# A change to a kernel

A Trainium2 kernel in raw Bass. Each change is traced through the code before it is run; then its result is given, and at the end why.

## The inputs

From the reference program:

~~~python
kernel_name = 'mk_seq_postln_d2_jaxref_r8_158de6'
~~~

The reference program's inputs, by name, type and shape:

~~~text
L0_attn_x: float32 [2, 1024, 128]
L0_attn_W_attn: float32 [128, 384]
L0_attn_b_attn: float32 [384]
L0_attn_W_proj: float32 [128, 128]
L0_attn_b_proj: float32 [128]
L0_attn_score_gain: float32 []
L0_ffn_gate_w: float32 [16, 128]
L0_ffn_Wg: float32 [16, 512, 128]
L0_ffn_Wu: float32 [16, 512, 128]
L0_ffn_Wd: float32 [16, 128, 512]
L0_ffn_Sg: float32 [256, 128]
L0_ffn_Su: float32 [256, 128]
L0_ffn_Sd: float32 [128, 256]
L1_attn_W_dq: float32 [128, 32]
L1_attn_W_uq: float32 [32, 128]
L1_attn_W_dkv: float32 [128, 32]
L1_attn_W_uk: float32 [32, 128]
L1_attn_W_uv: float32 [32, 128]
L1_attn_W_o: float32 [128, 128]
L1_ffn_Wg: float32 [128, 8]
L1_ffn_W1: float32 [8, 128, 256]
L1_ffn_W3: float32 [8, 128, 256]
L1_ffn_W2: float32 [8, 256, 128]
~~~

## The kernel

This version passes the check below. Parts that the changes do not touch are left out, as marked.

~~~python
from contextlib import ExitStack
import concourse.bass as bass
from concourse import mybir
F32 = mybir.dt.float32
BF16 = mybir.dt.bfloat16
F16 = mybir.dt.float16
I32 = mybir.dt.int32
U32 = mybir.dt.uint32
ALU = mybir.AluOpType
ACT = mybir.ActivationFunctionType
AX = mybir.AxisListType
P = 128
B = 2
T = 1024
# ... lines 15 to 18 left out
HQ = 4
NQ = B * H // HQ
BANK = 512
REP = 3
ROWS = REP * REP * D
VW = 32
EPS_LN = 1e-5
STEPS = [(0,)] + [(kt, KT - kt) for kt in range(1, KT // 2)] + [(KT // 2,)]
NS = len(STEPS)
POOL_HEADS = [3, 2, 3, 2, 2]
def pieces(s):
    out, at = [], 0
    for kt in STEPS[s]:
        out.append((kt, at, T - kt * P))
        at += T - kt * P
    return out, at
def cut(lo, hi, edges):
    out, at = [], lo
    while at < hi:
        nxt = min(hi, ((at - edges) // BANK + 1) * BANK + edges)
        out.append((at, nxt))
        at = nxt
    return out
def score_cuts(s):
    return [(kt, a, b, kt * P + a - at) for kt, at, n in pieces(s)[0] for a, b in cut(at, at + n, 0)]
def value_cuts(s):
    return [(kt, at + qa - kt * P, qa, qb) for kt, at, n in pieces(s)[0] for qa, qb in cut(kt * P, T, 0)]
def spread(main, extra):
    out, done = [], 0
    for n, item in enumerate(main):
        out.append(item)
        upto = len(extra) * (n + 1) // len(main)
        out += extra[done:upto]
        done = upto
    return out + extra[done:]
TAIL = [(i, hh) for i in range(KT - 1) for hh in range(HQ)]
TAIL_AT = [len(TAIL) * s // NS for s in range(NS + 1)]
def step_jobs(s):
    return spread([("c", hh) for hh in range(HQ)], [("u", n) for n in range(TAIL_AT[s], TAIL_AT[s + 1])])
JOBS = [(s, kind, n) for s in range(NS) for kind, n in step_jobs(s)]
NJ = len(JOBS)
STEP_AT = [[job[0] for job in JOBS].index(s) for s in range(NS)] + [NJ]
# ... lines 61 to 63 left out
TURN_AT, HELD, EVAC_AT = STEP_AT[2] + (2 - STEP_AT[2]) % 3, 6, STEP_AT[1] + 4
# ... lines 65 to 78 left out
MROWS = ROWS + REP
# ... lines 80 to 92 left out
def build(nc, a, out):
    with ExitStack() as whole:
        def sem(name):
            return whole.enter_context(nc.semaphore(name))
        def dram(name, shape, dt):
            return nc.dram_tensor(name, shape, dt, kind="Internal").ap()
        def sb(name, shape, dt, scope=whole):
            return scope.enter_context(nc.sbuf_tensor(name, shape, dt))
# ... lines 101 to 105 left out
        causal_ps = [whole.enter_context(nc.psum_tensor(f"causal_ps{i}", [P, T], F32)) for i in range(2)]
        tail_ps = whole.enter_context(nc.psum_tensor("tail_ps", [P, T], F32))
        acc_ps = whole.enter_context(nc.psum_tensor("acc_ps", [P, T], F32))
        slots = [*causal_ps, tail_ps]
        banks = [t[:, h * BANK:(h + 1) * BANK] for t in (causal_ps[0], causal_ps[1], tail_ps, acc_ps)
                 for h in range(2)]
        X = sb("X", [P, NT, P], F32)
# ... lines 113 to 115 left out
        Z = sb("Z", [P, NT, P], F32)
# ... lines 117 to 119 left out
        eps_ln = sb("eps_ln", [P, 1], F32)
# ... lines 121 to 156 left out
        v_sb = sem("v_sb")
        v_ready = sem("v_ready")
# ... lines 159 to 184 left out
        S = sb("S", [P, NT, E0], F32, M)
# ... lines 186 to 216 left out
        is_e = sb("is_e", [P, 8], F32, M)
        picked = sb("picked", [P, 2, 8, 16], F32, M)
        lists = sb("lists", [P, 2, 16], F32, M)
        turned_l = sb("turned_l", [P, 2, 2, 16, 8], F32, M)
        idx = sb("idx", [P, E0, NH], I32, M)
        carrier = sb("carrier", [P, 1], F32, M)
        idx_in = sb("idx_in", [P, 4, NH], I32, M)
        idx_out = sb("idx_out", [P, 4, NH], I32, M)
        G = sb("G", [P, 4, NH, XW], F32, M)
        w_tok = sb("w_tok", [P, 4, NH], F32, M)
        GT = sb("GT", [P, 2, CAP], F32, M)
        wg = sb("wg", [P, 4, I0], F32, M)
        wu = sb("wu", [P, 4, I0], F32, M)
        wd = sb("wd", [P, 4, I0], F32, M)
        act_e = sb("act_e", [P, 4, CAP], F32, M)
        hid_e = sb("hid_e", [P, 2, 4, CAP], F32, M)
        out_e = sb("out_e", [P, 2, NH, P], F32, M)
        M.close()
        N = ExitStack()
        w_down = sb("w_down", [P, 2 * DC], F32, N)
        w_up = sb("w_up", [2 * DC, 2, P], F32, N)
        latent = sb("latent", [2 * DC, B * T], F32, N)
        QM = sb("QM", [P, 2, HQ, T], BF16, N)
        KM = sb("KM", [P, 2, HQ, T], BF16, N)
        QE = sb("QE", [P, 2, HQ, T], BF16, N)
        KE = sb("KE", [P, 2, HQ, T], BF16, N)
        EX = sb("EX", [P, 2, HQ, T], F32, N)
        Esb = sb("Esb", [P, T], F32, N)
        projE = EX[:, :, :, :].rearrange("p a h t -> p (a h t)").rearrange("p (m t) -> p m t", t=T)
        mx = sb("mx", [P, 2, HQ, 12], F32, N)
        mxt = sb("mxt", [P, HQ, KT], F32, N)
        mparts = sb("mparts", [HQ * KT, REP, P], BF16, N)
        mrest = sb("mrest", [HQ * KT, P], F32, N)
        mask = sb("mask", [P, P], BF16, N)
# ... lines 251 to 256 stand in the diff
        GG = sb("GG", [P, NT, E1], F32, F)
        rowF = sb("rowF", [P, 3, NT], F32, F)
        cmp_a = sb("cmp_a", [P, NT, E1, E1], F32, F)
        cmp_b = sb("cmp_b", [P, NT, E1, E1], F32, F)
        lower = sb("lower", [P, E1, E1], F32, F)
        rankF = sb("rankF", [P, NT, E1], F32, F)
        GW = sb("GW", [P, NT, E1], F32, F)
        WT = sb("WT", [P, E1, NT], F32, F)
        w1 = sb("w1", [P, 2, F1], F32, F)
        w3 = sb("w3", [P, 2, F1], F32, F)
        w2 = sb("w2", [P, 2, F1 // P, P], F32, F)
        act_f = sb("act_f", [P, 3, BANK], F32, F)
        hid_f = sb("hid_f", [P, 2, F1 // P, BANK], F32, F)
        F.close()
        ln_var = sem("ln_var")
        ln_std = sem("ln_std")
        ln_rec = sem("ln_rec")
        ln_stat = sem("ln_stat")
        ln_x = sem("ln_x")
        res_in = sem("res_in")
        yt_full = sem("yt_full")
        yt_sb = sem("yt_sb")
        out_full = sem("out_full")
        z_sb = sem("z_sb")
        xt_full = sem("xt_full")
        xt_sb = sem("xt_sb")
        moe_w_in = sem("moe_w_in")
        sh_up = sem("sh_up")
        sh_act = sem("sh_act")
        sh_hid = sem("sh_hid")
        sh_down = sem("sh_down")
        sh_sum = sem("sh_sum")
        sh_out = sem("sh_out")
        logits = sem("logits")
# ... lines 291 to 298 left out
        found = sem("found")
        thr_full = sem("thr_full")
        marked = sem("marked")
        ranked = sem("ranked")
        token_hot = sem("token_hot")
        listed = sem("listed")
        list_sb = sem("list_sb")
        idx_full = sem("idx_full")
        idx_sb = sem("idx_sb")
        masks_ready = sem("masks_ready")
        gathered = [sem(f"gathered{k}") for k in range(4)]
        weights = [sem(f"weights{k}") for k in range(4)]
        g_turned = sem("g_turned")
        g_sb = sem("g_sb")
        up_full = sem("up_full")
        gelu_done = sem("gelu_done")
        hid_done = sem("hid_done")
        down_full = sem("down_full")
        out_sb = sem("out_sb")
        idx_ready = sem("idx_ready")
        scattered = sem("scattered")
        z_in = [sem(f"z_in{n}") for n in range(CH)]
        w2_in = sem("w2_in")
        lat_full = sem("lat_full")
        lat_sb = sem("lat_sb")
        max_in = [sem(f"max_in{i}") for i in range(2)]
        exp_in = [sem(f"exp_in{i}") for i in range(2)]
        ones_set = sem("ones_set")
        max_full = sem("max_full")
        max_done = sem("max_done")
        mx_ready = sem("mx_ready")
        mx_full = sem("mx_full")
        m_sb = sem("m_sb")
        m_chain = sem("m_chain")
# ... lines 333 to 338 stand in the diff
        e_normed = sem("e_normed")
        e_chain = sem("e_chain")
        f_gate_in = sem("f_gate_in")
        f_logits = sem("f_logits")
        f_max = sem("f_max")
        f_exp = sem("f_exp")
        f_win = [sem(f"f_win{i}") for i in range(2)]
        f_up = sem("f_up")
        f_act = sem("f_act")
        f_hid = sem("f_hid")
        f_y = sem("f_y")
        f_acc = sem("f_acc")
        block = whole.enter_context(nc.Block())
        def at_least(eng, s, value):
            if not isinstance(value, int) or value > 0:
                eng.wait_ge(s, value)
        def maxima(par, n, scores, reduce, op, **how):
            hh, c = MAX[n]
            (o0, step, cnt), groups = MAX_JOBS[c]
            w = groups[0][2]
            return reduce(mx[:, par, hh, o0:o0 + step * (cnt - 1) + 1:step],
                          scores[:, 0:cnt * w].rearrange("p (c w) -> p c w", w=w), AX.X, op, **how)
        @block.sync
        def _(sp):
            sp.dma_start(w_attn[:, 0:2 * P], a["w_qk"]).then_inc(w_in, 16)
            sp.dma_start(w_attn[:, 2 * P:3 * P], a["w_v"]).then_inc(w_in, 16)
            sp.dma_start(XT[:, 0:T], a["xT"][:, 0:T]).then_inc(xT_in[0], 16)
            sp.dma_start(b_cols[:, :], a["b_cols"]).then_inc(w_in, 16)
            sp.dma_start(b_v[:, :], a["b_attn"][2 * P:3 * P].unsqueeze(0).broadcast_to([P, P])).then_inc(w_in, 16)
            sp.dma_start(w_proj[:, :], a["w_proj"]).then_inc(w_in, 16)
            sp.dma_start(YT[:, 0, 0:P], a["b_proj"].unsqueeze(0).broadcast_to([P, P])).then_inc(w_in, 16)
            sp.dma_start(gain[:, :], a["gain"].broadcast_to([P, 1])).then_inc(w_in, 16)
            sp.dma_start(XT[:, T:2 * T], a["xT"][:, T:2 * T]).then_inc(xT_in[1], 16)
            sp.dma_start(X[:, :, :], a["x"].rearrange("(i p) c -> p i c", p=P)).then_inc(x_in, 16)
# ... lines 373 to 404 left out
            with sp.Fori(0, NQ // 2 - 1) as j:
                sp.wait_ge(step_summed, (2 * j + 1) * NS)
                load_quad(j + 1, 0)
                sp.wait_ge(step_summed, (2 * j + 2) * NS)
# ... lines 409 to 430 left out
            with sp.Fori(0, E0 // 4 - 1) as j:
# ... lines 432 to 448 left out
            def load_exp(k, par):
                sp.wait_ge(m_out, 16 * (2 * k + par + 1))
                g = par * (NQ // B) + k
                load_stack(QE[:, par, :, :], KE[:, par, :, :], g, exp_in[par])
                sp.dma_start(QE[ROWS:MROWS, par, :, :].rearrange("r h t -> r (h t)"), quad_of(m_rows, 2 * k + par)
# ... lines 454 to 458 left out
            sp.wait_ge(ones_set, 1)
# ... lines 460 to 464 left out
            with sp.Fori(0, NQ // 2 - 2) as j:
                for par in range(2):
# ... lines 467 to 469 left out
                    sp.wait_ge(exp_summed, NS * (2 * j + 1 + par))
                    load_exp(j + 1, par)
            for par in range(2):
                store_max(NQ - 2 + par)
                sp.wait_ge(exp_summed, NS * (NQ - 3 + par))
# ... lines 475 to 484 left out
            with sp.Fori(0, E1 // 2 - 1) as j:
# ... lines 486 to 494 left out
        def _(pe):
            pe.wait_ge(w_in, 16 * 7)
            for m in range(2 * B):
# ... lines 498 to 501 left out
                for n in range(T // BANK):
                    mm = pe.matmul(causal_ps[m % 2][:, n * BANK:(n + 1) * BANK],
# ... lines 504 to 506 left out
                if m % 2:
                    at_least(pe, v_sb, b)
# ... lines 509 to 513 left out
            pe.wait_ge(v_sb, B)
            pe.wait_ge(consts, 2)
            def fill(g, par, j):
# ... lines 517 to 521 left out
            def causal(slot, par, s, hh):
                for kt, c0, c1, q0 in score_cuts(s):
                    mm = pe.matmul(slot[:, c0:c1], KS[0:ROWS, par, hh, kt * P:(kt + 1) * P],
                                   QS[0:ROWS, par, hh, q0:q0 + c1 - c0], start=True, stop=True)
                return mm
            def tail(slot, par, s, n):
                i, hh = TAIL[n]
                w = T - (i + 1) * P
                for c0, c1 in cut(0, w, 0):
                    mm = pe.matmul(slot[:, c0:c1], QS[0:ROWS, par, hh, i * P:(i + 1) * P],
                                   KS[0:ROWS, par, hh, (i + 1) * P + c0:(i + 1) * P + c1], start=True, stop=True)
                return mm
            def sums(g, par, s, powered):
                rp, cuts = (par + s) % 2, value_cuts(s)
                def group(k):
                    kt, c0, qa, qb = cuts[k]
                    if k == 0 and powered:
                        pe.wait_ge(fourth_pool, NS * g + s + 1)
                        pe.wait_ge(fourth_dve, NS * g + s + 1)
                        if s == 0:
                            pe.wait_ge(v_ready, g + 1)
# ... lines 543 to 546 left out
                    for hh in range(HQ):
                        src, w = (R4, VS[:, par, kt, hh * VW:(hh + 1) * VW]) if powered else (R1, sum_sel[:, :])
                        last = powered and kt == STEPS[-2 if qb <= BANK else -1][0]
                        mm = pe.matmul(acc_ps[hh * VW:(hh + 1) * VW, qa:qb], w,
                                       src[:, rp, hh, c0:c0 + qb - qa],
                                       start=(kt == 0 and not powered), stop=last, tile_position=(0, hh * VW))
# ... lines 553 to 561 left out
            def quad(g, k, par, first=False):
                pe.wait_ge(stack_in[par], 16 * STACK_DMAS * (k + 1))
                for s in range(NS):
                    early = [] if first and s < 2 else (
                        sums(g, par, s - 2, True) if s >= 2 else sums(g - 1, 1 - par, NS - 2 + s, True))
                    late = [] if s == 1 or (first and s == 0) else (
                        sums(g, par, s - 1, False) if s else sums(g - 1, 1 - par, NS - 1, False))
                    if s == 1:
                        late = sums(g, par, 0, False)
                    jobs = []
                    for j in range(STEP_AT[s], STEP_AT[s + 1]):
                        if j == TURN_AT and not first:
                            jobs.append(lambda: turn(g - 1))
                        jobs.append(lambda j=j: fill(g, par, j))
                    at = EVAC_AT - STEP_AT[s] + 2 if s == 1 else 4
                    for job in jobs[:2] + spread(jobs[2:4], early) + jobs[4:at] + spread(jobs[max(at, 4):], late):
                        job()
            quad(0, 0, 0, first=True)
            with pe.Fori(0, NQ // 2 - 1) as j:
# ... lines 581 to 583 left out
            for job in (sums(NQ - 1, 1, NS - 1, False) + sums(NQ - 1, 1, NS - 2, True)
                        + sums(NQ - 1, 1, NS - 1, True)):
# ... lines 586 to 627 left out
            pe.wait_ge(masks_ready, 3)
# ... lines 629 to 631 left out
            with pe.Fori(0, CH) as n:
# ... lines 633 to 645 left out
            with pe.Fori(3 * CH, ROUNDS) as r:
# ... lines 647 to 651 left out
            for c, flag in ((0, above), (1, equal)):
                pe.matmul(banks[2][:, c * 2 * P:(c + 1) * 2 * P], before_t[:, :],
                          flag[:, :, :].rearrange("p i e -> p (i e)"), start=True, stop=False, skip_group_check=True)
                for h in range(2):
# ... lines 656 to 660 left out
                    for n, (cnt, w) in enumerate(more):
                        mm = pe.matmul(banks[2][:, c * 2 * P + h * P:c * 2 * P + (h + 1) * P],
                                       cnt.broadcast_to([P, P]), w[:, :], start=False,
                                       stop=(h == 1 and n == len(more) - 1), skip_group_check=True)
# ... lines 665 to 724 left out
            with pe.Fori(1, E0 // 4 - 1) as j:
# ... lines 726 to 732 left out
            for m in range(2 * B):
# ... lines 734 to 736 left out
                for n in range(T // BANK):
                    mm = pe.matmul(causal_ps[m % 2][:, n * BANK:(n + 1) * BANK], w_up[r0:r0 + DC, 0, :],
                                   latent[r0:r0 + DC, b * T + n * BANK:b * T + (n + 1) * BANK], start=True, stop=True)
                mm.then_inc(proj_full, 1)
                if m % 2:
                    at_least(pe, v_sb, B + b if b else 0)
                    for i in range(KT):
                        mm = pe.matmul(tail_ps[:, i * P:(i + 1) * P], latent[DC:2 * DC, b * T + i * P:b * T + (i + 1) * P],
                                       w_up[DC:2 * DC, 1, :], start=True, stop=True)
                    mm.then_inc(v_full, 1)
            pe.wait_ge(rest_done, 2 * REP * B + 2 * (REP - 1) * (B - 1) + 2)
            pe.wait_ge(v_sb, 2 * B)
            def row_scores(slot, par, n):
                hh, c = MAX[n]
                at = 0
                for i, k0, w in MAX_JOBS[c][1]:
                    diag = k0 + w == (i + 1) * P
                    mm = pe.matmul(slot[:, at:at + w], QM[0:ROWS, par, hh, i * P:(i + 1) * P],
                                   KM[0:ROWS, par, hh, k0:k0 + w], start=True, stop=not diag, skip_group_check=True)
                    if diag:
                        mm = pe.matmul(slot[:, at + w - P:at + w], mask[:, :], identb[:, :],
                                       start=False, stop=True, skip_group_check=True)
                    at += w
                return mm
            def max_job(g, par, n):
                at_least(pe, max_done, len(MAX) * (g - 2) + n - 1)
                if n < 2:
                    at_least(pe, m_sb, g)
                    at_least(pe, e_normed, g - 2)
                row_scores(tail_ps[:, n % 2 * BANK:(n % 2 + 1) * BANK], par, n).then_inc(max_full, 1)
            def first_job(g, i):
                i += len(MAX) * g
                at_least(pe, first_max, i - 5)
                row_scores(banks[i % 6], g, i % len(MAX)).then_inc(first_full, 1)
                if i == len(MAX) + FIRST_TURN - 1:
                    turn_max(0, acc_ps)
            def turn_max(g, slot=tail_ps):
                pe.wait_ge(mx_ready, g + 1)
                pe.transpose(slot[0:HQ * KT, 0:P], mxt[:, :, :], ident[:, :]).then_inc(mx_full, 1)
            def exp_scores(g, par, s, hh):
                cuts = score_cuts(s)
                def one(n):
                    kt, c0, c1, q0 = cuts[n]
# ... lines 780 to 790 stand in the diff
            def exp_sums(g, par, s):
                rp, cuts = (par + s) % 2, value_cuts(s)
# ... lines 793 to 799 stand in the diff
                    for hh in range(HQ):
                        mm = pe.matmul(acc_ps[hh * VW:(hh + 1) * VW, qa:qb], VS[:, par, kt, hh * VW:(hh + 1) * VW],
                                       EX[:, rp, hh, c0:c0 + qb - qa], start=(kt == 0),
                                       stop=(kt == STEPS[-2 if qb <= BANK else -1][0]), tile_position=(0, hh * VW))
                    if k == len(cuts) - 1:
                        mm.then_inc(exp_summed, 1)
                return [(2 * (qb - qa), lambda k=k: group(k)) for k, (_, _, qa, qb) in enumerate(cuts)]
            def turn_exp(g):
                pe.wait_ge(e_out, g + 1)
                for i in range(KT):
                    mm = pe.transpose(tail_ps[:, i * P:(i + 1) * P], Esb[:, i * P:(i + 1) * P], ident[:, :])
                mm.then_inc(e_turned, 1)
            def run_all(jobs):
                for _, job in jobs:
                    job()
            def among(jobs, extra):
                out, done, passed, total = [], 0, 0, sum(w for w, _ in jobs)
                for w, job in jobs:
                    while done < len(extra) and passed + w / 2 >= total * (done + 0.5) / len(extra):
                        out.append(extra[done])
                        done += 1
                    out.append((w, job))
                    passed += w
                return out + extra[done:]
            def max_part(g, par, s):
                return [(0, lambda n=n: max_job(g, par, n)) for n in range(MAX_AT[s], MAX_AT[s + 1])]
            pe.wait_ge(masks_ready, 5)
            for g in range(2):
                pe.wait_ge(max_in[g], 16 * STACK_DMAS)
                for i in range(len(MAX)):
                    first_job(g, i)
            pe.wait_ge(first_max, 2 * len(MAX))
            def exp_quad(g, k, par, with_max, first=False, turn_maxima=True):
                pe.wait_ge(exp_in[par], 16 * (STACK_DMAS + 1) * (k + 1))
                if with_max:
                    pe.wait_ge(max_in[par], 16 * STACK_DMAS * (k + 2))
                for hh in range(2):
                    run_all(exp_scores(g, par, 0, hh))
                if first:
                    turn_max(1, acc_ps)
                    pe.wait_ge(m_sb, 2)
                else:
                    if turn_maxima:
                        turn_max(g + 1)
                    run_all(exp_sums(g - 1, 1 - par, NS - 1))
                run_all(exp_scores(g, par, 0, 2))
                if not first:
                    pe.wait_ge(m_sb, g + 2 if turn_maxima else NQ)
                    at_least(pe, e_normed, g - 1)
                    turn_exp(g - 1)
# ... lines 850 to 856 stand in the diff
            with pe.Fori(1, NQ // 2 - 1) as j:
                exp_quad(2 * j, j, 0, True)
                exp_quad(2 * j + 1, j, 1, True)
            exp_quad(NQ - 2, NQ // 2 - 1, 0, False)
            exp_quad(NQ - 1, NQ // 2 - 1, 1, False, turn_maxima=False)
            run_all(exp_sums(NQ - 1, 1, NS - 1))
            pe.wait_ge(e_normed, NQ - 1)
            turn_exp(NQ - 1)
            project(1)
            pe.wait_ge(f_gate_in, 16)
            turn_x(2, lambda n: route(n, gate1, E1, f_logits))
            pe.wait_ge(f_max, 1)
            KF = F1 // P
            def ffn_up(e, k, n, first):
                for m in range(KF):
                    c = CH * KF * e + KF * n + m
                    ring = (KF * n + m) % 2
                    if not (first and n == 0):
                        pe.wait_ge(f_hid, c - 1)
                    for w, o in ((w1, 0), (w3, 1)):
                        mm = pe.matmul(banks[2 * ring + o], w[:, k, m * P:(m + 1) * P],
                                       XT[:, n * BANK:(n + 1) * BANK], start=True, stop=True)
                    mm.then_inc(f_up, 1)
            def ffn_down(e, k, n, first):
                pe.wait_ge(f_hid, CH * KF * e + KF * (n + 1))
                if not (first and n < 2):
                    pe.wait_ge(f_acc, CH * e + n - 1)
                for i in range(CT):
                    for m in range(KF):
                        mm = pe.matmul(banks[4 + n % 2][:, i * P:(i + 1) * P], hid_f[:, n % 2, m, i * P:(i + 1) * P],
                                       w2[:, k, m, :], start=(m == 0), stop=(m == KF - 1))
                mm.then_inc(f_y, 1)
            def ffn_two(e, kk, first):
                for k in range(2):
# ... lines 891 to 898 left out
            with pe.Fori(1, E1 // 2) as j:
                ffn_two(2 * j, j, False)
        @block.scalar
        def _(act):
            def rests(layer, b, n, m):
                return 2 * REP * b + 2 * n + m + 1 if layer == 0 else 2 * REP * B + 2 * (REP - 1) * b + 2 * (n - 1) + m + 1
            def cut_parts(layer, values):
                for b in range(B):
                    for n in range(REP):
                        for m in range(2):
# ... lines 909 to 913 left out
                            src = causal_ps[m][:, :] if layer and n == 0 else values[:, 2 * b + m, :]
                            act.activation(pt[:, m, n, :], src, ACT.Copy).then_inc(part_done, 1)
            cut_parts(0, proj)
            def drain(g, par, j):
# ... lines 918 to 920 left out
                if (kind, n) == ("c", 0):
                    at_least(act, relu_summed, NS * g + s - 1)
                    at_least(act, square_done, 2 * (NS * g + s - 1))
# ... lines 924 to 927 left out
            def keep(slot, par, s, hh):
                rp, width = (par + s) % 2, pieces(s)[1]
# ... lines 930 to 934 left out
            def evacuate(g):
                act.wait_ge(step_summed, NS * (g + 1))
# ... lines 937 to 945 left out
            with act.Fori(1, NQ // 2) as j:
# ... lines 947 to 954 left out
            def deviation(layer, n):
                act.wait_ge(ln_var, CH * layer + n + 1)
                act.activation(spread_sb[:, 0, n * CT:(n + 1) * CT], mean_var[:, n * CT:(n + 1) * CT, 1], ACT.Sqrt,
                               bias=eps_ln[:, 0:1]).then_inc(ln_std, 1)
# ... lines 959 to 971 left out
            with act.Fori(0, CH) as n:
# ... lines 973 to 975 left out
            act.wait_ge(masks_ready, 4)
# ... lines 977 to 988 left out
            with act.Fori(1, E0 // 4) as j:
# ... lines 990 to 996 left out
            def exps_of(g, par, s, hh):
                rp, width = (par + s) % 2, pieces(s)[1]
                act.wait_ge(exp_full, HQ * NS * g + HQ * s + hh + 1)
                if hh == 0:
                    at_least(act, exp_summed, NS * g + s - 1)
                act.activation(EX[:, rp, hh, 0:width], causal_ps[hh % 2][:, 0:width], ACT.Exp,
                               scale=float(D) ** -0.5).then_inc(exp_done, 1)
            def exp_evacuate(g):
                act.wait_ge(exp_summed, NS * (g + 1))
                at_least(act, e_turned, g)
                act.activation(Esb[:, :], acc_ps[:, :], ACT.Copy).then_inc(e_out, 1)
            def exp_quad(g, par, first=False):
                for s in range(NS):
# ... lines 1010 to 1015 left out
            with act.Fori(1, NQ // 2 - 1) as j:
# ... lines 1017 to 1033 left out
            with act.Fori(1, E1) as e:
# ... lines 1035 to 1038 left out
        def _(dve):
            chained = [0]
            def link(ins):
                ins.then_inc(dve_chain, 1)
                chained[0] += 1
                dve.wait_ge(dve_chain, chained[0])
            dve.memset(eps_ln[:, :], EPS_LN)
# ... lines 1046 to 1051 left out
            link(dve.tensor_scalar(gain_tmp[:, :], gain[:, :], 0.0, 2.0, ALU.is_ge, ALU.mult))
            dve.tensor_scalar(gain_sign[:, :], gain_tmp[:, :], -1.0, None, ALU.add)
# ... lines 1054 to 1061 left out
            for b in range(B):
                q, k = proj[:, 2 * b, :], proj[:, 2 * b + 1, :]
                dve.wait_ge(proj_full, 2 * b + 1)
                dve.tensor_scalar(q, causal_ps[0][:, :], b_cols[:, 0:1], gain_sign[:, :],
                                  ALU.add, ALU.mult).then_inc(rest_done, 1)
                dve.wait_ge(proj_full, 2 * b + 2)
                link(dve.tensor_scalar(k, causal_ps[1][:, :], b_cols[:, 1:2], 0.0, ALU.add, ALU.add,
# ... lines 1069 to 1073 left out
                dve.tensor_tensor(Y[:, b, :, :], tail_ps[:, :].rearrange("p (i c) -> p i c", c=P),
                                  b_v[:, :].unsqueeze(1).broadcast_to([P, KT, P]), ALU.add).then_inc(v_sb, 1)
            dve.wait_ge(upto_ready, 2)
            def square(g, par, s):
                rp, width = (par + s) % 2, pieces(s)[1]
                at_least(dve, step_summed, NS * g + s - 1)
                for h0 in (0, 2):
# ... lines 1081 to 1083 left out
                    dve.wait_ge(square_done, 2 * NS * g + 2 * s + h0 // 2 + 1)
                    for kt, at, _ in pieces(s)[0]:
                        ins = dve.tensor_tensor(R4[:, rp, h0:h0 + 2, at:at + P], R4[:, rp, h0:h0 + 2, at:at + P],
                                                upto[:, :].unsqueeze(1).broadcast_to([P, 2, P]), ALU.mult)
                    ins.then_inc(mask_done, 1)
            def fourth(g, par, s):
                rp, width, h0 = (par + s) % 2, pieces(s)[1], POOL_HEADS[s]
                dve.wait_ge(mask_done, 2 * NS * g + 2 * s + 2)
# ... lines 1092 to 1098 left out
            def normalise(k, par):
# ... lines 1100 to 1103 left out
                def then(ins):
                    ins.then_inc(dve_chain, 1)
                    step[0] += 1
                    dve.wait_ge(dve_chain, base + per * g + step[0])
                base, per, step = chained[0], 7, [0]
                then(dve.tensor_tensor(sums, got[:, :, :, D + 1], tails[:, par, :, :], ALU.add))
                then(dve.tensor_scalar(z, sums, 2.0 / T, 1e-6, ALU.mult, ALU.add))
# ... lines 1111 to 1113 left out
                then(dve.scalar_tensor_tensor(den, z4, 1e-6, got[:, :, :, D], ALU.mult, ALU.add))
# ... lines 1115 to 1117 left out
            def quad(k, par, first=False):
                g = 2 * k + par
                for s in range(NS):
# ... lines 1121 to 1125 left out
            with dve.Fori(0, NQ // 2 - 1) as j:
# ... lines 1127 to 1131 left out
            def residual(layer, n):
                dve.wait_ge(out_full, CH * layer + n + 1)
                dve.tensor_tensor(Z[:, n * CT:(n + 1) * CT, :], X[:, n * CT:(n + 1) * CT, :],
                                  banks[2 + n % 2].rearrange("p (i d) -> p i d", d=P), ALU.add).then_inc(z_sb, 1)
                dve.wait_ge(z_sb, CH * layer + n + 1)
            def moments(layer, n):
                for i in range(n * CT, (n + 1) * CT):
                    dve.bn_stats(stats[:, i, :], Z[:, i, :]).then_inc(ln_stat, 1)
                for i in range(n * CT, (n + 1) * CT):
                    dve.wait_ge(ln_stat, NT * layer + i + 1)
                    ins = dve.bn_aggr(mean_var[:, i, :], stats[:, i, :])
                ins.then_inc(ln_var, 1)
            def standardise(layer, n):
# ... lines 1145 to 1147 left out
                for i in range(n * CT, (n + 1) * CT):
                    ins = dve.tensor_scalar(X[:, i, :], Z[:, i, :], mean_var[:, i, 0:1], spread_sb[:, 1, i:i + 1],
                                            ALU.subtract, ALU.mult)
                ins.then_inc(ln_x, 1)
# ... lines 1152 to 1166 left out
            link(dve.tensor_reduce(row2[:, :], S[:, :, :], AX.X, ALU.add))
# ... lines 1168 to 1177 left out
            def search_round(r, between=None):
                for c in range(1, 4):
                    ins = dve.tensor_scalar(over[:, 2 * P * (c - 1):2 * P * c], sc_all, cand[:, c:c + 1].bitcast(F32), 0.0,
                                            ALU.is_ge, ALU.add, accum_out=count[:, c:c + 1])
                ins.then_inc(counted, 1)
# ... lines 1183 to 1186 left out
                dve.scalar_tensor_tensor(reached[:, :], banks[0][:, 0:4], CAP - 0.5, cand[:, :].bitcast(F32),
                                         ALU.is_ge, ALU.mult).then_inc(search, 1)
# ... lines 1189 to 1197 left out
            def shared_out(n):
                dve.wait_ge(sh_down, n + 1)
                dve.tensor_tensor(Z[:, bass.ds(n * CT, CT), :], X[:, bass.ds(n * CT, CT), :],
                                  banks[5].rearrange("p (i d) -> p i d", d=P), ALU.add).then_inc(sh_sum, 1)
            search_round(0)
            with dve.Fori(0, CH) as n:
# ... lines 1204 to 1206 left out
            with dve.Fori(3 * CH + 1, ROUNDS) as r:
                search_round(r)
            dve.nop().then_inc(found, 1)
            for c, op in ((0, ALU.is_gt), (1, ALU.is_equal)):
                for h in range(2):
                    dve.tensor_scalar(over[:, (2 * c + h) * P:(2 * c + h + 1) * P], SC[:, h, :], thr[:, 0:1].bitcast(F32), 0.0, op,
                                      ALU.add, accum_out=tile_counts[:, c, h:h + 1])
# ... lines 1214 to 1221 left out
            dve.scalar_tensor_tensor(rank_a[:, :], banks[2][:, 0:2 * P], -big,
                                     above[:, :, :].rearrange("p i e -> p (i e)"), ALU.add, ALU.mult)
            link(dve.scalar_tensor_tensor(rank_b[:, :], banks[2][:, 2 * P:4 * P], -big,
                                          equal[:, :, :].rearrange("p i e -> p (i e)"), ALU.add, ALU.mult))
            link(dve.scalar_tensor_tensor(slot[:, :], rank_a[:, :], big, rank_b[:, :], ALU.add, ALU.add))
# ... lines 1227 to 1230 left out
            dve.wait_ge(masks_ready, 4)
# ... lines 1232 to 1239 left out
            for q in range(2):
                link(dve.tensor_tensor(picked[:, q, :, :], banks[3 + q][:, 0:P].rearrange("p (e b) -> p e b", b=16),
                                       own_e[:, :, :], ALU.mult))
                link(dve.tensor_reduce(lists[:, q, :], picked[:, q, :, :].rearrange("p e b -> p b e"), AX.X, ALU.add))
                for h in range(NH):
                    ins = dve.tensor_tensor(turned_l[:, q, h, :, :], own_hi[:, :, :],
                                            lists[:, q, h * 8:(h + 1) * 8].unsqueeze(1).broadcast_to([P, 16, 8]),
                                            ALU.mult)
            ins.then_inc(list_sb, 1)
# ... lines 1249 to 1266 left out
            def weigh(j, k):
# ... lines 1268 to 1270 left out
                for h in range(NH):
                    ins = dve.tensor_scalar(out_e[:, k % 2, h, :], banks[6 + k % 2][:, h * P:(h + 1) * P],
                                            w_tok[:, k, h:h + 1], None, ALU.mult)
                ins.then_inc(out_sb, 1)
# ... lines 1275 to 1287 left out
            with dve.Fori(1, E0 // 4 - 1) as j:
# ... lines 1289 to 1293 left out
            for b in range(B):
                take_rests(1, b, projE, causal_ps)
                dve.wait_ge(v_full, B + b + 1)
                dve.tensor_copy(Y[:, b, :, :], tail_ps[:, :].rearrange("p (i c) -> p i c", c=P)).then_inc(v_sb, 1)
# ... lines 1298 to 1302 left out
            def parts_of_max(g, par):
# ... lines 1304 to 1315 left out
                def then(n, ins):
                    ins.then_inc(m_chain, 1)
# ... lines 1318 to 1348 left out
            with dve.Fori(1, NQ // 2 - 1) as j:
# ... lines 1350 to 1361 left out
            link(dve.tensor_reduce(rowF[:, 1, :], GG[:, :, :], AX.X, ALU.add))
# ... lines 1363 to 1373 left out
            dve.wait_ge(masks_ready, 6)
# ... lines 1375 to 1381 left out
            link(dve.tensor_tensor(cmp_a[:, :, :, :], cmp_a[:, :, :, :], cmp_b[:, :, :, :], ALU.add))
            link(dve.tensor_reduce(rankF[:, :, :], cmp_a[:, :, :, :], AX.X, ALU.add))
            link(dve.scalar_tensor_tensor(GW[:, :, :], rankF[:, :, :], TOP - 0.5, GG[:, :, :], ALU.is_lt, ALU.mult))
            link(dve.tensor_reduce(rowF[:, 0, :], GW[:, :, :], AX.X, ALU.add))
# ... lines 1386 to 1388 left out
            def add_up(e, n, first):
# ... lines 1390 to 1392 left out
                for i in range(CT):
# ... lines 1394 to 1396 left out
                    ins = dve.scalar_tensor_tensor(Z[:, t, :], banks[4 + n % 2][:, i * P:(i + 1) * P], w, before_it[:, t, :],
                                                   ALU.mult, ALU.add)
                ins.then_inc(f_acc, 1)
# ... lines 1400 to 1410 left out
            with dve.Fori(1, E1 - 1) as e:
# ... lines 1412 to 1416 left out
        def _(pool):
            pool.wait_ge(consts, 1)
            pool.affine_select(out=ident[:, :], in_=ident[:, :], compare_op=ALU.is_equal, fill=0.0, base=0,
                               pattern=[[-1, P]], channel_multiplier=1).then_inc(consts, 1)
            pool.memset(upto[:, :], 1.0).then_inc(upto_ready, 1)
            pool.wait_ge(upto_ready, 1)
            pool.affine_select(out=upto[:, :], in_=upto[:, :], compare_op=ALU.is_ge, fill=0.0, base=0,
                               pattern=[[1, P]], channel_multiplier=-1).then_inc(upto_ready, 1)
# ... lines 1425 to 1428 left out
            def take_v(k, par):
                heads = slice(HQ * D * k, HQ * D * (k + 1)) if isinstance(k, int) else bass.ds(k * (HQ * D), HQ * D)
                pool.tensor_copy(VS[:, par, :, :].rearrange("p i (h w) -> p i h w", w=VW)[:, :, :, 0:D],
                                 Y[:, par, :, heads].rearrange("p i (h d) -> p i h d", d=D)).then_inc(v_ready, 1)
            def quad(g, par, after=None):
                for s in range(NS):
                    if s == 3 and after is not None:
                        at_least(pool, step_summed, NS * g)
                        take_v(after, 1 - par)
                    rp, width = (par + s) % 2, pieces(s)[1]
                    for h0, h1 in ((0, 2), (2, POOL_HEADS[s])):
                        if h0 < h1:
                            pool.wait_ge(mask_done, 2 * NS * g + 2 * s + h0 // 2 + 1)
                            ins = pool.tensor_tensor(R4[:, rp, h0:h1, 0:width], R4[:, rp, h0:h1, 0:width],
                                                     R4[:, rp, h0:h1, 0:width], ALU.mult)
                    ins.then_inc(fourth_pool, 1)
            pool.wait_ge(x_in, 16)
            pool.wait_ge(w_in, 16 * 7)
            pool.tensor_tensor(X[:, :, :], X[:, :, :], YT[:, 0, 0:P].unsqueeze(1).broadcast_to([P, NT, P]),
                               ALU.add).then_inc(res_in, 1)
            pool.wait_ge(upto_ready, 4)
            pool.wait_ge(v_sb, 1)
            take_v(0, 0)
            pool.wait_ge(v_sb, B)
            quad(0, 0, after=0)
            quad(1, 1, after=1)
            with pool.Fori(1, NQ // 2 - 1) as j:
                quad(2 * j, 0, after=j)
                quad(2 * j + 1, 1, after=j + 1)
            quad(NQ - 2, 0, after=NQ // 2 - 1)
            quad(NQ - 1, 1)
            pool.wait_ge(normed, NQ)
            def link(n, ins):
                ins.then_inc(pool_chain, 1)
                pool.wait_ge(pool_chain, n)
            pool.iota(iota_i[:, :], pattern=[[0, P // E0], [1, E0]], base=0, channel_multiplier=0)
            link(1, pool.memset(same_e[:, :], 0.0))
            for o in range(-(P // E0) + 1, P // E0):
                link(o + 8 + 1, pool.affine_select(out=same_e[:, :], in_=same_e[:, :], compare_op=ALU.not_equal, fill=1.0,
                                                   base=o * E0, pattern=[[-1, P]], channel_multiplier=1))
            link(17, pool.memset(own_e[:, :, :], 1.0))
            pool.affine_select(out=before_e[:, :], in_=same_e[:, :], compare_op=ALU.is_gt, fill=0.0, base=0,
                               pattern=[[1, P]], channel_multiplier=-1).then_inc(masks_ready, 1)
            link(18, pool.memset(rank_a[:, 0:P], 1.0))
            pool.affine_select(out=before_t[:, :], in_=rank_a[:, 0:P], compare_op=ALU.is_gt, fill=0.0, base=0,
                               pattern=[[1, P]], channel_multiplier=-1).then_inc(masks_ready, 1)
            link(19, pool.affine_select(out=own_e[:, :, :], in_=own_e[:, :, :], compare_op=ALU.is_ge, fill=0.0, base=0,
                                        pattern=[[-16, 8], [0, 16]], channel_multiplier=1))
            link(20, pool.affine_select(out=own_e[:, :, :], in_=own_e[:, :, :], compare_op=ALU.is_ge, fill=0.0, base=15,
                                        pattern=[[16, 8], [0, 16]], channel_multiplier=-1))
            link(21, pool.tensor_copy(is_e[:, :], own_e[:, :, 0]))
            link(22, pool.memset(own_hi[:, :, :], 0.0))
            for e in range(8):
                link(23 + e, pool.affine_select(out=own_hi[:, :, :], in_=own_hi[:, :, :], compare_op=ALU.not_equal,
                                                fill=1.0, base=-16 * e, pattern=[[-1, 16], [0, 8]],
                                                channel_multiplier=1))
            link(31, pool.tensor_copy(iota16[:, :], iota_i[:, 0:16]))
            link(32, pool.iota(iota_i[:, 0:NT], pattern=[[P, NT]], base=0, channel_multiplier=1))
            pool.tensor_copy(token[:, :], iota_i[:, 0:NT]).then_inc(masks_ready, 1)
            pool.wait_ge(masks_ready, 3)
            pool.nop().then_inc(masks_ready, 1)
            def carry_waits():
                pool.tensor_tensor(carrier[:, :], eps_ln[:, :], eps_ln[:, :], ALU.add)
# ... lines 1492 to 1499 left out
            def scatter(j, k):
# ... lines 1501 to 1506 left out
                    pool.wait_ge(scattered, 16 * NH * e)
                carry_waits()
                for h in range(NH):
                    pool.indirect_dma_start(out=moe_rows, in_=out_e[:, k % 2, h, :], in_offset=None,
                                            out_offset=bass.IndirectOffsetOnAxis(ap=idx_out[:, k, h:h + 1].bitcast(U32), axis=0),
                                            compute_op=ALU.add).then_inc(scattered, 16)
            ORDER = [("g", 0), ("g", 1), ("s", 0), ("g", 2), ("s", 1), ("g", 3), ("s", 2), ("s", 3)]
            def scat_at(j, k):
                order = ORDER if not isinstance(j, int) or j < 3 else [o for o in ORDER if o[0] == "s"]
                return order.index(("s", k)) + 1
            pool.wait_ge(idx_sb, 1)
            pool.wait_ge(xs_out, 16 * 2)
            for k in range(4):
                gather(k, k)
            pool.wait_ge(idx_ready, 4)
            for k in range(4):
                fetch(k)
            pool.wait_ge(sh_out, 16 * CH)
            def four_experts(j):
                for n, (kind, k) in enumerate(ORDER):
                    if kind == "g":
                        pool.wait_ge(g_sb, 4 * j + k + 1)
                        gather(4 * j + 4 + k, k)
                        pool.wait_ge(idx_ready, 4 + 8 * j + n + 1)
                        carry_waits()
                        fetch(k)
                    else:
                        scatter(j, k)
            four_experts(0)
            with pool.Fori(1, E0 // 4 - 1) as j:
                four_experts(j)
            for k in range(4):
                scatter(E0 // 4 - 1, k)
            pool.wait_ge(w2_in, 16 * 6)
            pool.tensor_copy(identb[:, :], ident[:, :])
# ... lines 1542 to 1557 stand in the diff
                               pattern=[[1, E1], [-1, E1]], channel_multiplier=0).then_inc(masks_ready, 1)
def _column_major(a):
    return a.reshape(a.shape[0], -1, HQ, D).transpose(0, 1, 3, 2).reshape(a.shape[0], -1)
_INS = {
    "x": ("L0_attn_x", lambda a: a.reshape(B * T, P)),
    "xT": ("L0_attn_x", lambda a: a.reshape(B * T, P).T),
    "w_qk": ("L0_attn_W_attn", lambda a: _column_major(a[:, 0:2 * P])),
    "w_v": ("L0_attn_W_attn", lambda a: a[:, 2 * P:3 * P]),
    "b_attn": ("L0_attn_b_attn", lambda a: a),
    "b_cols": ("L0_attn_b_attn", lambda a: _column_major(a[None, 0:2 * P]).reshape(2, P).T),
    "w_proj": ("L0_attn_W_proj", lambda a: a),
    "b_proj": ("L0_attn_b_proj", lambda a: a),
    "gain": ("L0_attn_score_gain", lambda a: a.reshape(1)),
    "gate_t": ("L0_ffn_gate_w", lambda a: a.T),
    "wg_t": ("L0_ffn_Wg", lambda a: a.transpose(0, 2, 1)),
    "wu_t": ("L0_ffn_Wu", lambda a: a.transpose(0, 2, 1)),
    "wd_t": ("L0_ffn_Wd", lambda a: a.transpose(0, 2, 1)),
    "sg_t": ("L0_ffn_Sg", lambda a: a.T),
    "su_t": ("L0_ffn_Su", lambda a: a.T),
    "sd_t": ("L0_ffn_Sd", lambda a: a.T),
    "w_dq": ("L1_attn_W_dq", lambda a: a),
    "w_uq": ("L1_attn_W_uq", lambda a: _column_major(a)),
    "w_dkv": ("L1_attn_W_dkv", lambda a: a),
    "w_uk": ("L1_attn_W_uk", lambda a: _column_major(a)),
    "w_uv": ("L1_attn_W_uv", lambda a: a),
    "w_o": ("L1_attn_W_o", lambda a: a),
    "gate1": ("L1_ffn_Wg", lambda a: a),
    "w1": ("L1_ffn_W1", lambda a: a),
    "w3": ("L1_ffn_W3", lambda a: a),
    "w2": ("L1_ffn_W2", lambda a: a),
}
def kernel(**inputs):
    import numpy as _np
    import concourse.bacc as _bacc
# ... lines 1592 to 1602 left out
~~~

## The check

Each version is built for the chip and then run in the instruction-level simulator with its race detector on. The run must end, and the outputs must be finite and agree with the reference within bounds. A version can fail by a data race, a semaphore race, a deadlock, NaN or inf, wrong values, a read of memory that it has not written, or a refusal by the build. The simulator fills memory that was never written with NaN and refuses most reads of bytes that still belong to an earlier tile.

## Change 1, to the kernel above

~~~diff
--- before.py
+++ after.py
@@ -251,6 +251,7 @@
         identb = sb("identb", [P, P], BF16, N)
         mask_f = sb("mask_f", [P, P], F32, N)
         den = sb("den", [P, KT * HQ], F32, N)
+        holder = sb("holder", [P, 2, NS, HQ], F32, N)
         N.close()
         F = ExitStack()
         gate1 = sb("gate1", [P, E1], F32, F)
@@ -333,6 +334,7 @@
         m_out = sem("m_out")
         exp_full = sem("exp_full")
         exp_done = sem("exp_done")
+        exp_masked = sem("exp_masked")
         exp_summed = sem("exp_summed")
         e_out = sem("e_out")
         e_turned = sem("e_turned")
@@ -780,11 +782,7 @@
                     if n == 0:
                         at_least(pe, exp_done, HQ * NS * g + HQ * s + hh - 1)
                     mm = pe.matmul(causal_ps[hh % 2][:, c0:c1], KE[0:MROWS, par, hh, kt * P:(kt + 1) * P],
-                                   QE[0:MROWS, par, hh, q0:q0 + c1 - c0], start=True, stop=q0 != kt * P,
-                                   skip_group_check=True)
-                    if q0 == kt * P:
-                        mm = pe.matmul(causal_ps[hh % 2][:, c0:c0 + P], identb[:, :], mask[:, :],
-                                       start=False, stop=True, skip_group_check=True)
+                                   QE[0:MROWS, par, hh, q0:q0 + c1 - c0], start=True, stop=True)
                     if n == len(cuts) - 1:
                         mm.then_inc(exp_full, 1)
                 return [(c1 - c0, lambda n=n: one(n)) for n, (_, c0, c1, _) in enumerate(cuts)]
@@ -793,7 +791,7 @@
                 def group(k):
                     kt, c0, qa, qb = cuts[k]
                     if k == 0:
-                        pe.wait_ge(exp_done, HQ * NS * g + HQ * (s + 1))
+                        pe.wait_ge(exp_masked, HQ * NS * g + HQ * (s + 1))
                         if s == 0:
                             at_least(pe, e_out, g)
                             pe.wait_ge(v_ready, NQ + g + 1)
@@ -850,7 +848,7 @@
                 run_all(exp_scores(g, par, 0, 3))
                 for s in range(1, NS):
                     jobs = [cut for hh in range(HQ) for cut in exp_scores(g, par, s, hh)]
-                    jobs = spread(jobs, exp_sums(g, par, s - 1))
+                    jobs = jobs[:2] + spread(jobs[2:], exp_sums(g, par, s - 1))
                     run_all(among(jobs, max_part(g + 2, par, s)) if with_max else jobs)
             exp_quad(0, 0, 0, True, first=True)
             exp_quad(1, 0, 1, True)
@@ -1542,16 +1540,33 @@
             link(33, pool.memset(mask_f[:, :], 0.0))
             pool.affine_select(out=mask[:, :], in_=mask_f[:, :], compare_op=ALU.is_ge, fill=NEG, base=0,
                                pattern=[[1, P]], channel_multiplier=-1).then_inc(masks_ready, 1)
-            pool.wait_ge(masks_ready, 5)
-            pool.memset(KE[64:96, :, :, :], 1.0).then_inc(ones_set, 1)
-            pool.wait_ge(ones_set, 1)
             for par in range(2):
                 pool.wait_ge(v_sb, B + par + 1)
                 take_v(0, par)
-            with pool.Fori(0, NQ // 2 - 1) as j:
-                for par in range(2):
-                    pool.wait_ge(exp_summed, NS * (2 * j + par + 1))
-                    take_v(j + 1, par)
+            pool.wait_ge(masks_ready, 5)
+            pool.wait_ge(v_ready, NQ + 2)
+            pool.memset(KE[64:96, :, :, :], 1.0).then_inc(ones_set, 1)
+            pool.wait_ge(ones_set, 1)
+            def hide_later(g, par, after=None):
+                for s in range(NS):
+                    for hh in range(HQ):
+                        pool.wait_ge(exp_done, HQ * NS * g + HQ * s + hh + 1)
+                        pool.tensor_tensor(holder[:, par, s, hh:hh + 1], eps_ln[:, :], eps_ln[:, :], ALU.add)
+                        for _, at, _ in pieces(s)[0]:
+                            diag = EX[:, (par + s) % 2, hh, at:at + P]
+                            ins = pool.affine_select(out=diag, in_=diag, compare_op=ALU.is_ge, fill=0.0, base=0,
+                                                     pattern=[[1, P]], channel_multiplier=-1)
+                        ins.then_inc(exp_masked, 1)
+                    if s == 1 and after is not None:
+                        pool.wait_ge(exp_summed, NS * g)
+                        take_v(after, 1 - par)
+            hide_later(0, 0)
+            hide_later(1, 1, after=1)
+            with pool.Fori(1, NQ // 2 - 1) as j:
+                hide_later(2 * j, 0, after=j)
+                hide_later(2 * j + 1, 1, after=j + 1)
+            hide_later(NQ - 2, 0, after=NQ // 2 - 1)
+            hide_later(NQ - 1, 1)
             pool.wait_ge(e_normed, NQ)
             link(34, pool.memset(lower[:, :, :], 1.0))
             pool.affine_select(out=lower[:, :, :], in_=lower[:, :, :], compare_op=ALU.is_gt, fill=0.0, base=0,
~~~

### Trace

1. The hunks in order.
 - `holder`, F32 [P, 2, NS, HQ], joins scope N.
 - Semaphore `exp_masked` is added.
 - `exp_scores` loses the `identb`/`mask` matmul into `causal_ps` and now uses `stop=True`.
 - `exp_sums` waits on `exp_masked` instead of `exp_done`.
 - The PE order for s >= 1 puts two score cuts ahead of the sums.
 - Pool: `take_v(0, par)` moves ahead of the KE memset, a `v_ready` wait is added, and the `take_v` loop becomes `hide_later`, which zeroes diagonal blocks of `EX` in place.

2. Constants. T = 1024 and KT = 8 give STEPS (0), (1,7), (2,6), (3,5), (4), so NS = 5, matching the five entries of `POOL_HEADS`. `holder` costs 2*5*4*4 = 160 bytes per partition. The total cannot be formed, and the growth is small. `holder` is written by Pool and never read. It reads `eps_ln`, which the DVE memset at the start and which `carry_waits` already reads on Pool. Both are legal SBUF operands.

3. Does `holder` collide with a scope M or F tensor sharing its bytes? Its first write follows `exp_done` >= 1, long after the MoE phase whose results feed this layer. Its last write precedes the last `exp_masked` increment, hence precedes `e_normed` = NQ. The F loads are in lines left out. `holder` is last in N, after 64 KiB of QM..KE and 32 KiB of EX, and no printed line shows an overlap.

4. Is the PSUM group still right? `start=True, stop=True` for each cut. For s = 1 the pieces are kt 1 at 0..896 and kt 7 at 896..1024, with cuts 0-512, 512-896 and 896-1024. Bank 1 takes two groups in disjoint columns. The second start clears written bits but not data, as the Trainium skill's PSUM page states, and nothing accumulates afterwards. Layer 0's `causal` has the same form, but the reason it holds is that each group is one matmul.

5. Does the select hide the correct triangle? The output partition of `exp_scores` is the key (KE stationary) and the column is the query. Pattern [[1, P]] with multiplier -1 keeps i - p >= 0, query >= key, and otherwise fills 0.0. The removed `mask` used the same predicate with fill NEG. The diagonal was where `q0 == kt * P`, i.e. a == at, and `pieces(s)[0]` yields exactly those `at`: 0 for s = 0; 0 and 896 for s = 1; 0 and 768 for s = 2; 0 and 640 for s = 3; 0 for s = 4. All lie inside the width that ACT wrote.

6. Could exp overflow on unmasked entries? `m_rows` subtracts a maximum over allowed keys only, since `row_scores` still adds `mask`. A future key may exceed that maximum, so exp can exceed 1. Overflow needs an excess near 88 after the scale D**-0.5. The inputs come from normalised activations through projections, so that is improbable, though no printed line bounds it. The select replaces finite values with exact zero, so the sum column of VS agrees too.

7. `exp_masked` counts. One increment per head, HQ*NS = 20 per quad. PE waits for 20g + 4(s+1): for g = 0, s = 0 that is 4, after heads 0..3 of step 0; g = 3, s = 2 gives 72 = 60 + 12; the last, g = NQ-1, s = 4, gives 20*NQ, all of them. Two-piece steps increment only on the second select. Does that cover the first? The GPSIMD page has each core work through its queue, and completion requires all eight cores, so the last one completing covers its predecessor on every core. In-place selects read and write each core's own partitions, and the two blocks are disjoint.

8. Can ACT overwrite EX while Pool or PE uses it? ACT at (g, s) waits for `exp_summed` >= 5g + s - 1, so the sums two steps back are done. The ring index (par+s)%2 continues across quads because NS is odd: g = 1, s = 0 uses slot 1, whose last user was g = 0, s = 3, and the wait is 4. Those sums waited on `exp_masked`, so the Pool write is ordered too. Pool itself waits for `exp_done` 20g + 4s + hh + 1, i.e. exactly the head it edits. Closed.

9. `take_v` accounting. Layer 0 increments `v_ready`: 1 + 1 + 1 + 2(NQ/2-2) + 1 = NQ. Layer 1: 2 up front, `hide_later(1,1,after=1)` one, the loop 2(NQ/2-2), and `hide_later(NQ-2)` one, NQ in all. Targets: g = 1 writes VS[0] for quad 2, g = 2 writes VS[1] with k = 1 for quad 3, g = NQ-2 writes for NQ-1. Each comes after `exp_summed` >= 5g, so quad g-1, the last reader of VS[1-par], has finished. PE's wait NQ+g+1 for g = 2 is the third increment.

10. Deadlock? Pool at g, s = 1 waits for 5g. PE issues `exp_sums(g-1, NS-1)` after the first two heads of step 0, needing masks of g-1 only, which Pool has passed. The score for head 2 at s = 0 waits on the exp of head 0, gated by `exp_summed` 5g - 1, already issued. For s = 4 there are four one-cut jobs: two go first, and head 2 waits on ACT head 0, gated by 5g + 3, produced during s = 3. Sums of step 3 need all its exps, whose scores are already issued. `exp_sums(g,0)` needs `v_ready` NQ+g+1, given by Pool in quad g-1, and `e_out` g, which depends on 5g sums. No cycle.

11. `ones_set` is now later: after `v_sb` B+2. `masks_ready` 5 is incremented before that, so PE does not stall. The V copy in DVE depends on projections and the cut parts; the SP lines around `ones_set` are partly left out, and no printed line ties V to it. The memset still precedes every KE load, since `sp.wait_ge(ones_set, 1)` stands before them. `mask` and `identb` are still made and used by `row_scores`.

12. Weighing: no certain fault was found. The riskiest new access is Pool's in-place write of `EX` between ACT's exp and PE's read, closed by `pool.wait_ge(exp_done, ...)` and `pe.wait_ge(exp_masked, HQ * NS * g + HQ * (s + 1))`. Residual doubts are an exp overflow on hidden entries and the SP order in lines left out. The forecast is a pass.

Verdict before the run: it passes the check (chance of passing: 87 in 100).

### Result

The version passed the check. It also gave the right result on a Trainium2 chip.

## Why change 1 passed

A near version failed with a data race:

~~~text
RaceCondition: Serialization hazard (Pool instruction with Q7 core 4 writing SBUF partitions 64-79 then Pool instruction with Q7 core 0 writing SBUF partitions 64-79): the earlier instruction is Pool instruction #240 and engine Pool is only synchronized with Pool instructions through #238 when the current instruction issues; two Q7 cores both reading, or both writing, the same 16 SBUF partitions at the same time can corrupt data and hang the Pool engine (seen on trn2 hardware). Make the Pool engine wait for the earlier instruction's completion before it issues the current one.
Earlier instruction:
[cut]
~~~

From that version to this one:

~~~diff
--- before.py
+++ after.py
@@ -1545,4 +1545,5 @@
                 take_v(0, par)
             pool.wait_ge(masks_ready, 5)
+            pool.wait_ge(v_ready, NQ + 2)
             pool.memset(KE[64:96, :, :, :], 1.0).then_inc(ones_set, 1)
             pool.wait_ge(ones_set, 1)
~~~

The easiest place to break was the Pool order around `pool.memset(KE[64:96, :, :, :], 1.0)`. The change moves both `take_v(0, par)` calls ahead of it. `take_v` copies into `VS` on all partitions, so core 4 writes 64-79. The memset starts at partition 64, so its core 0 writes 64-79.

`v_sb` is incremented by DVE, and `masks_ready` 5 comes from the `mask` select issued before the copies. Neither shows that a copy finished. `pool.wait_ge(v_ready, NQ + 2)` does: layer 0 gives NQ increments, and the two copies bring the count to NQ + 2.

The near version lacks only that line. Its message has core 4 and then core 0 writing 64-79, with Pool synchronized through #238 while #240 is the earlier instruction. #240 is likely the second `take_v` and the current one the memset; the message as printed names neither. The rule that two Q7 cores must not both write the same 16 partitions at once comes from the message.

Before the change the memset followed `masks_ready` 5, and `pool.wait_ge(ones_set, 1)` stood between it and the copies. Here that wait still separates it from `hide_later`, whose `EX` edits are ordered by `exp_done` and `exp_masked`.

The trace in hindsight. The pass was forecast, but no step tested the hazard that the near version met. Step 11 saw the move, yet weighed only stalls and KE loads and never compared the memset's cores with those of `take_v`. Step 12 consequently named the `EX` write as the riskiest access.

Step 10 is false in "given by Pool in quad g-1": for g = 0 and g = 1 the targets NQ + 1 and NQ + 2 are met by the two copies before any `hide_later`; it holds from g = 2.

Steps 7, 8 and 9 recount correctly and close the new `EX` and `VS` traffic. Steps 3 and 11 leaned on left-out SP lines, and step 6 guessed at input size. The result settles those doubts for the check's inputs; other inputs were not run.

To carry over. When Pool instructions are reordered, check each pair whose operands start at different partitions for two Q7 cores both reading, or both writing, the same 16 partitions, and find the wait or explicit drain between them that shows the earlier one's completion.
